# A change to a kernel

A Trainium2 kernel in raw Bass. Each change is traced through the code before it is run; then its result is given, and at the end why.

## The inputs

From the reference program:

~~~python
kernel_name = 'mk_flamingo_gated_d2_seqx_r8_2b9ef7'
~~~

The reference program's inputs, by name, type and shape:

~~~text
x: float32 [2, 512, 128]
ctx_1024: float32 [2, 77, 128]
mask_BxS2_bk0: bool [2, 77]
g_xattn: float32 [2]
g_ffn: float32 [2]
L0_xattn_Wq: float32 [128, 128]
L0_xattn_Wk: float32 [64, 128]
L0_xattn_Wv: float32 [128, 128]
L0_xattn_Wo: float32 [128, 128]
L0_xattn_lambda_q1: float32 [64]
L0_xattn_lambda_k1: float32 [64]
L0_xattn_lambda_q2: float32 [64]
L0_xattn_lambda_k2: float32 [64]
L0_ffn_Wr: float32 [128, 8]
L0_ffn_br: float32 [8]
L0_ffn_W1: float32 [8, 128, 512]
L0_ffn_b1: float32 [8, 512]
L0_ffn_W2: float32 [8, 512, 128]
L0_ffn_b2: float32 [8, 128]
L1_xattn_Wq: float32 [128, 1024]
L1_xattn_Wkv: float32 [128, 2048]
L1_xattn_Wo: float32 [1024, 128]
L1_xattn_bo: float32 [128]
L1_ffn_clip_x: float32 [1]
L1_ffn_clip_down: float32 [1]
L1_ffn_w_gate: float32 [352, 128]
L1_ffn_w_up: float32 [352, 128]
L1_ffn_w_down: float32 [128, 352]
~~~

## The kernel

This version passes the check below. Parts that the changes do not touch are left out, as marked.

~~~python
import math
from contextlib import ExitStack
import concourse.bass as bass
from concourse import mybir
F32 = mybir.dt.float32
F32R = mybir.dt.float32r
BF16 = mybir.dt.bfloat16
U8 = mybir.dt.uint8
ALU = mybir.AluOpType
ACT = mybir.ActivationFunctionType
AX = mybir.AxisListType.X
P = 128
B, N, D = 2, 512, 128
S = 77
# ... lines 15 to 17 left out
E, F = 8, 512
# ... lines 19 to 22 left out
HS = H1 * S
NB = -(-HS // P)
I = 352
# ... lines 26 to 40 left out
G3 = [(0, 3), (3, 3), (6, 2)]
# ... lines 42 to 49 left out
def build(nc, x, early, late, mask, l1w_in, ffnw_in, experts, out):
    st = ExitStack()
    with st:
# ... lines 53 to 56 left out
        ps = st.enter_context(nc.psum_tensor("ps", [P, 8, 512], F32))
# ... lines 58 to 130 left out
        kvo = sb("kvo", [P, B * NB * D])
        kv1T = kvo[:, 0:2 * NI * B * S].rearrange("p (a i s) -> p a i s", a=2, i=NI)
        kT1, vT1 = kv1T[:, 0, :, :], kv1T[:, 1, :, :]
        VO = kvo[:].rearrange("p (b j d) -> p b j d", b=B, j=NB)
# ... lines 135 to 142 left out
        PTB = [A1[:].rearrange("p b h s -> p (b h s)")[:, 0:NB * P].rearrange("p (j d) -> p j d", d=P),
               SC[:].rearrange("p b h s -> p (b h s)")[:, 0:NB * P].rearrange("p (j d) -> p j d", d=P)]
# ... lines 145 to 173 left out
        names = """x_loaded0 x_loaded1 x_loaded2 early_loaded late_loaded mask_loaded l1wa_loaded l1wb_loaded
            ffnw_loaded pool_const mask_ready dve_step pool_step
            xnb_ready b1_loaded2 lam_summed tanh_ready lam_exp tgli_ready kv0_ready kv0_evac v0_ready v0_evac vv_ready a0_ready a0_evac vv_evac
            ve_ready rstd_ready xn_ready xt_ready xt_evac xt_evac_d sc0_ready nmx0_ready exp0_ready w_ready wt_ready wt_evac
            pv_ready sq_ready rms_ready wt_evac_d x1_ready x2t_ready xhi_ready xlo_ready xt2_evac
            logit_ready lgsub_ready lgexp_ready gate_ready gt_ready gt_evac gt_stored
            prep_ready pevac_a pevac_d usum_ready u_ready urow_evac row_added
            acct_ready x2_ready xb_ready vo_ready vo_evac
            wmx_ready wqf_ready wgu_ready wgu_evac wq_ready wq_evac sd_evac
            x1t_ready x1t_evac sc1_ready sc1_masked nmx1_ready exp1_ready pr_ready pt_ready pt_evac pv1_ready x3_ready
            xmx_ready xmxa_ready sxi_ready qf_a qf_d qt_ready q_ready gu_ready sl_ready h_ready hmx_ready hmxa_ready
            shi_ready hqf_ready hqf_ready_p hqb_ready dn_ready o_ready out_ready out_stored
            raw_loaded0 raw_loaded1 b1_loaded wr0_loaded b1t_ready b1_evac b1_stored g_loaded0 g_loaded1 g_loaded2
            w1_folded b1_placed whi_ready w1_split w2_split wr_ready up_done hi_ready lo_ready down_done y_mul y_done""".split()
        s = {n: sem(n) for n in names}
# ... lines 189 to 195 stand in the diff
        GB = 3
        GTB = [7, 3]
        ACCB = [6, 0]
        SIDE = [6, 7]
        def adds(k):
            return k - k // E
        def same_bank(k):
            return max((j for j in range(k) if YB[j] == YB[k]), default=-1)
# ... lines 204 to 213 stand in the diff
        VOU = [(b, j0, nj) for b in range(B) for j0, nj in ((0, 4), (4, 4), (8, 2))]
        GUB = 2
        XMB, HMB = 7, 0
        HQ_DVE, HQ_POOL = 0, 4
        def prep_copies(unit, copy):
            kind, n0, cnt, par, bank = unit
            if kind in ("kT", "vT"):
                dst = (kT1 if kind == "kT" else vT1)[:, n0:n0 + cnt, :]
                return copy(dst.rearrange("p i d -> p (i d)"), ps[:, bank, 0:cnt * B * S], 1.0)
            src = ps[:, bank, 0:cnt * B * S].rearrange("p (i b s) -> p i b s", b=B, s=S)
            dst = A1[:] if kind == "A" else VOT[:].rearrange("p b (h s) -> p b h s", s=S)
            dst = dst.rearrange("p b (i two) s -> p i two b s", two=2)[:, n0:n0 + cnt, par, :, :]
            return copy(dst, src, DH ** -0.5 if kind == "A" else 1.0)
        def part_of(n):
            return range(0, 4) if n == 0 else range(4, NB)
        block = st.enter_context(nc.Block())
        @block.sync
        def _(eng):
# ... lines 232 to 243 left out
            def load_gates(k):
                half, e = divmod(k, E)
                if k >= 3:
                    eng.wait_ge(s["y_mul"], k - 2)
# ... lines 248 to 257 left out
                              s["b1_loaded"], 16)
            eng.dma_start(l1w[:, 0:2 * INNER], l1w_in[:, 0:2 * INNER]).then_inc(s["l1wa_loaded"], 16)
            eng.dma_start(xs[:, 4:5, :], xv[:, 0, 2:3, :]).then_inc(s["x_loaded2"], 16)
            eng.dma_start(xs[:, 5:8, :], xv[:, 1, 0:3, :]).then_inc(s["x_loaded2"], 16)
            late_w0 = late_at["wr"][0]
            eng.dma_start(wr0[:], late[0:1, late_w0:late_w0 + E].broadcast_to([P, E])).then_inc(s["wr0_loaded"], 16)
            load_expert(1)
            eng.dma_start(mask_u8[:].rearrange("p b s -> p (b s)"), mask).then_inc(s["mask_loaded"], 16)
            eng.dma_start(l1w[:, 2 * INNER:], l1w_in[:, 2 * INNER:]).then_inc(s["l1wb_loaded"], 16)
            eng.wait_ge(s["b1_evac"], 1)
            eng.dma_start(b1_dram, b1rows[:]).then_inc(s["b1_stored"], 16)
            eng.wait_ge(s["b1_stored"], 16)
            for e0, n, row in B1[1:]:
# ... lines 271 to 277 stand in the diff
            for k in range(3):
                load_gates(k)
            load_expert(4)
            load_expert(5)
            load_gates(3)
            load_expert(6)
            load_gates(4)
            load_expert(7)
            for k in range(5, E):
                load_gates(k)
            store_gates(1)
            for k in range(E, 2 * E):
                load_gates(k)
# ... lines 291 to 298 left out
        def _(eng):
# ... lines 300 to 307 left out
            def inv_rms(c):
                t0, t1 = CH_T0[c], CH_T0[c] + 2
                eng.wait_ge(s["sq_ready"], c + 1)
                step(eng.tensor_scalar(ms[:, t0:t1], ss[:, t0:t1], 1.0 / D, EPS, ALU.mult, ALU.add))
                eng.tensor_tensor(rms[:, t0:t1], ms[:, t0:t1], mhalf[:, t0:t1], ALU.pow).then_inc(s["rms_ready"], 1)
# ... lines 313 to 334 left out
            inv_rms(0)
            low1(0)
            inv_rms(1)
            inv_root(3, 0, 2)
            inv_root(4, 2, 4)
            eng.wait_ge(s["xn_ready"], 4)
            low2(0)
            fold_rows(1)
            inv_root(5, 4, 8)
            low1(1)
            low2(1)
            eng.wait_ge(s["mask_loaded"], 16)
            step(eng.tensor_scalar(maskadd[:], mask_u8[:], -1.0, -NEG, ALU.add, ALU.mult))
            eng.affine_select(out=maskadd[:], in_=maskadd[:], compare_op=ALU.is_ge, fill=NEG,
                              base=(N // P - 1) * P + CAUSAL - 1, pattern=[[0, B], [-1, S]],
# ... lines 350 to 364 stand in the diff
                w = D if c < 6 else I
                last = eng.tensor_scalar(wqf[:, c * D:c * D + w], wf_raw[:, c * D:c * D + w], winv[:, c:c + 1],
                                         MAGIC, ALU.mult, ALU.add)
            last.then_inc(s["wqf_ready"], 1)
            inv_root(8, 0, 2)
            eng.wait_ge(s["urow_evac"], 1)
            step(eng.tensor_tensor(urow[:], urow[:], tbo[:].unsqueeze(1).broadcast_to([P, B, D]), ALU.add))
            eng.wait_ge(s["x2_ready"], 2)
            for b, t0, t1 in ((0, 2, 4), (0, 4, 5), (1, 5, 8)):
                eng.tensor_tensor(xs[:, t0:t1, :], xs[:, t0:t1, :], urow[:, b, :].unsqueeze(1).broadcast_to([P, t1 - t0, D]),
                                  ALU.add).then_inc(s["row_added"], 1)
            def add_y(k):
                eng.wait_ge(s["y_mul"], k + 1)
# ... lines 378 to 392 left out
        def _(eng):
# ... lines 394 to 398 left out
            def exps(c):
                eng.wait_ge(s["nmx0_ready"], c + 1)
                for j in range(2):
                    for h in range(2):
                        i = 2 * (CH_T0[c] + j) + h
                        last = eng.activation(E0[:, CH_T0[c] + j, h, :], ps[:, PVB[c], (2 * j + h) * S:(2 * j + h + 1) * S],
                                              ACT.Exp, bias=nmx0[:, i:i + 1], accum_out=se0[:, i:i + 1])
                last.then_inc(s["exp0_ready"], 1)
            def wt_evac(c):
                bank = c if c < 2 else PVB[c]
                eng.wait_ge(s["wt_ready"], c + 1)
                t0 = CH_T0[c] % HTILE
                eng.activation(wT[:, t0:t0 + 2, :].rearrange("p t d -> p (t d)"), ps[0:S, bank, 0:2 * P], ACT.Copy).then_inc(
                    s["wt_evac"], 1)
            def squares(c):
                eng.wait_ge(s["pv_ready"], c + 1)
                for j in range(2):
                    t = CH_T0[c] + j
                    last = eng.activation(xn[:, t, :], ps[:, PVB[c], 2 * j * D:(2 * j + 1) * D], ACT.Square,
                                          accum_out=ss[:, t:t + 1])
                last.then_inc(s["sq_ready"], 1)
# ... lines 420 to 432 left out
            def prep_evac(u):
                eng.wait_ge(s["prep_ready"], u + 1)
                prep_copies(PREP[u], copy).then_inc(s["pevac_a"], 1)
            def high_input(c):
                eng.wait_ge(s["x2t_ready"], c + 1)
                eng.activation(xhi[:, 256 * c:256 * (c + 1)], ps[:, X2B[c], X2C[c]:X2C[c] + 256], ACT.Copy).then_inc(s["xhi_ready"], 1)
            def input_copy(c):
                eng.wait_ge(s["xlo_ready"], c + 1)
                copy(xT[:, 256 * c:256 * (c + 1)], ps[:, X2B[c], X2C[c]:X2C[c] + 256], 1.0).then_inc(s["xt2_evac"], 1)
# ... lines 442 to 447 left out
            def context_sum(b):
                eng.wait_ge(s["pevac_a"], on_act(len(PREP) - 1))
# ... lines 450 to 453 left out
            def vo_evac(v):
                b, j0, nj = VOU[v]
                eng.wait_ge(s["vo_ready"], v + 1)
                full = min(nj, HS // P - j0)
                last = copy(VO[:, b, j0:j0 + full, :].rearrange("p j d -> p (j d)"), ps[:, SIDE[v % 2], 0:full * P], 1.0)
                if full < nj:
                    w = HS % P
                    last = copy(VO[0:w, b, j0 + full, :], ps[0:w, SIDE[v % 2], full * P:(full + 1) * P], 1.0)
                last.then_inc(s["vo_evac"], 1)
# ... lines 463 to 466 left out
            def wgu_evac(n):
                eng.wait_ge(s["wgu_ready"], n + 1)
                eng.activation(wguT[:, n, :, :].rearrange("p t d -> p (t d)"), ps[:, SIDE[n], 0:IT * P], ACT.Copy,
                               bias=-MAGIC).then_inc(s["wgu_evac"], 1)
# ... lines 471 to 476 left out
            def exps1(b, h0, h1):
                for h in range(h0, h1):
                    if h in [g0 for g0, nh in HG]:
                        eng.wait_ge(s["nmx1_ready"], 3 * b + [g0 for g0, nh in HG].index(h) + 1)
                    last = eng.activation(PR[:, b, h * S:(h + 1) * S], SC[:, b, h, :], ACT.Exp, bias=nmx1[:, b, h:h + 1],
                                          accum_out=se1[:, b, h:h + 1])
                if h1 == H1:
                    last.then_inc(s["exp1_ready"], 1)
            def probs_evac(b):
# ... lines 486 to 491 left out
                copy(dst[0:w, 9, :], ps[0:w, SCB[2], P:2 * P], 1.0).then_inc(s["pt_evac"], 1)
# ... lines 493 to 505 left out
            exps(0)
            eng.wait_ge(s["b1t_ready"], 1)
            eng.activation(b1rows[:], ps[0:E * FT, 2, 2 * P:3 * P], ACT.Copy).then_inc(s["b1_evac"], 1)
            exps(1)
# ... lines 510 to 512 left out
            eng.wait_ge(s["tgli_ready"], 1)
            eng.activation(VV[:, :, 1, :], vvp[:, :, 1, :], ACT.Copy, scale=tgli[0:S, :]).then_inc(s["vv_evac"], 1)
            place_b1(0)
            squares(0)
            wt_evac(1)
            high1(0)
            squares(1)
            prep_evac(1)
            prep_evac(2)
            high2(0)
            prep_evac(N_A)
            prep_evac(N_A + 1)
# ... lines 525 to 533 stand in the diff
                    eng.wait_ge(s["down_done"], n - 3)
                eng.activation(hhi[:, n % 4, :], ps[:, UPB[n % 3], :], ACT.Relu).then_inc(s["hi_ready"], 1)
                if n == 1:
                    router_exp(0)
                if n in (0, 5, 8, 11, 14, 17, 20):
                    place_b1(max((n + 1) // 3, 1))
                    high1(max((n + 1) // 3, 1))
# ... lines 541 to 593 stand in the diff
            for u in range(2 * IT):
                half, it = divmod(u, IT)
                rows = P if it < 2 else ILAST
                eng.wait_ge(s["gu_ready"], u + 1)
                if u >= 2:
                    eng.wait_ge(s["h_ready"], u - 1)
                eng.activation(sl[0:rows, u % 2, :], ps[0:rows, 2 * (u % 3) + GUB, :], ACT.Silu,
                               scale=gsx[0:rows, it:it + 1]).then_inc(s["sl_ready"], 1)
            eng.wait_ge(s["shi_ready"], 1)
            for u in range(2 * IT):
                if u not in (HQ_DVE, HQ_POOL):
                    half, it = divmod(u, IT)
# ... lines 606 to 612 left out
        def _(eng):
# ... lines 614 to 624 left out
            def scores(c):
# ... lines 626 to 634 left out
            def weights_transposed(c):
                bank = c if c < 2 else PVB[c]
                eng.wait_ge(s["w_ready"], c + 1)
                for j in range(2):
                    last = tr(ps[0:S, bank, j * P:(j + 1) * P], Wt[:, CH_T0[c] + j, :])
                last.then_inc(s["wt_ready"], 1)
            def attend(c):
                if c == 0:
                    eng.wait_ge(s["wt_evac_d"], 1)
                else:
                    eng.wait_ge(s["wt_evac"], c)
                for j in range(2):
                    t = CH_T0[c] + j
                    last = mm(ps[:, PVB[c], 2 * j * P:2 * (j + 1) * P], wT[:, t % HTILE, :],
                              VV[:, BATCH[t], :, :].rearrange("s a d -> s (a d)"))
                last.then_inc(s["pv_ready"], 1)
            def input_transposes(c):
                eng.wait_ge(s["xn_ready"], 3 + c)
# ... lines 653 to 659 stand in the diff
                    last = tr(ps[:, X2B[c], X2C[c] + j * P:X2C[c] + (j + 1) * P], xn[:, CH_T0[c] + j, :])
                last.then_inc(s["x2t_ready"], 1)
            def product(u, m):
                kind, n0, cnt, par, bank = PREP[u]
                rows, i = slice(par * DH, (par + 1) * DH), n0 + m
                dst = ps[:, bank, m * B * S:(m + 1) * B * S]
                if kind in ("kT", "vT"):
                    o = (INNER if kind == "vT" else 0) + i * P
                    done = mm(dst, wkv1_sb[:, o:o + P], ctxT)
                elif kind == "A":
                    done = mm(dst, wq1T[rows, i, :], kT1[rows, i, :])
                else:
                    done = mm(dst, wo1_sb[rows, i, :], vT1[rows, i, :])
                if m == cnt - 1:
                    done.then_inc(s["prep_ready"], 1)
            def prep_keys(u):
                if u == 0:
                    eng.wait_ge(s["l1wa_loaded"], 16)
                if u == 2:
                    eng.wait_ge(s["pevac_d"], 1)
                for m in range(PREP[u][2]):
                    product(u, m)
            def prep_pair(u):
                if u < N_VT:
# ... lines 684 to 690 stand in the diff
                    eng.wait_ge(s["x1_ready"], 4)
                for m in range(PREP[u][2]):
                    product(u, m)
                    product(u + 1, m)
# ... lines 695 to 703 stand in the diff
                eng.wait_ge(s["xt2_evac"], 2 * half + 2)
                eng.wait_ge(s["wr_ready"], 1)
                if half == 0:
                    eng.wait_ge(s["x1_ready"], 1)
                for j in range(HTILE):
                    t = half * HTILE + j
                    last = mm(ps[:, GB, j * E:(j + 1) * E], xT[:, t * P:(t + 1) * P], wr_sb[:])
                last.then_inc(s["logit_ready"], 1)
            def gates_transposed(half):
                eng.wait_ge(s["gate_ready"], half + 1)
                for j in range(HTILE):
                    last = tr(ps[0:E, GTB[half], j * P:(j + 1) * P], gate[:, half * HTILE + j, :])
                last.then_inc(s["gt_ready"], 1)
            def vo(v):
                b, j0, nj = VOU[v]
                eng.wait_ge(s["pevac_a"], on_act(len(PREP) - 1))
                if v >= 2:
                    eng.wait_ge(s["vo_evac"], v - 1)
                for m in range(nj):
                    w = min(P, HS - (j0 + m) * P)
                    last = tr(ps[0:w, SIDE[v % 2], m * P:(m + 1) * P], VOT[:, b, (j0 + m) * P:(j0 + m) * P + w])
                last.then_inc(s["vo_ready"], 1)
            def wgu_transposed(n):
                eng.wait_ge(s["wqf_ready"], 1)
                eng.wait_ge(s["vo_evac"], len(VOU) - 1 + n)
                for t in range(IT):
                    c = n * IT + t
                    last = tr(ps[:, SIDE[n], t * P:(t + 1) * P], wqf[:, c * D:(c + 1) * D])
                last.then_inc(s["wgu_ready"], 1)
            def wd_transposed():
                eng.wait_ge(s["wgu_evac"], 1)
# ... lines 735 to 738 left out
            def context_rows():
                eng.wait_ge(s["usum_ready"], B)
                eng.wait_ge(s["wgu_evac"], 2)
                for b in range(B):
                    last = spread(ps[:, SIDE[1], b * P:(b + 1) * P], usum[:, b:b + 1])
                last.then_inc(s["u_ready"], 1)
            def scores1(b, gi):
# ... lines 746 to 764 left out
            def attend1(b, j0, j1):
                eng.wait_ge(s["pt_evac"], b + 1)
                for j in range(j0, j1):
                    w = min(P, HS - j * P)
                    last = mm(ps[:, SCB[2], (2 + b) * P:(3 + b) * P], PTB[b][0:w, j, :], VO[0:w, b, j, :], j == 0, j == NB - 1)
                if j1 == NB:
                    last.then_inc(s["pv1_ready"], 1)
# ... lines 772 to 781 left out
            scores(0)
# ... lines 783 to 785 left out
            scores(1)
            eng.wait_ge(s["v0_evac"], 1)
            for b in range(B):
                last = mm(ps[0:S, 5, b * 256 + P:b * 256 + 2 * P], kv0T[:, 1, b * S:(b + 1) * S], woT)
            last.then_inc(s["vv_ready"], 1)
            eng.wait_ge(s["late_loaded"], 16)
            tr(ps[0:E * FT, 2, 2 * P:3 * P], b1T).then_inc(s["b1t_ready"], 1)
            weights_transposed(0)
            prep_keys(0)
            eng.wait_ge(s["vv_evac"], 1)
            attend(0)
            weights_transposed(1)
            prep_keys(1)
            attend(1)
            prep_keys(2)
# ... lines 801 to 807 stand in the diff
                    eng.wait_ge(s["whi_ready"], 2 * e + 1)
                if n == half * E * FT:
                    eng.wait_ge(s["xlo_ready"], 2 * half + 2)
                if n == 0:
                    eng.wait_ge(s["pevac_a"], on_act(N_A + 3))
                if n == 2:
                    eng.wait_ge(s["xt2_evac"], 2)
                if n >= 3:
                    eng.wait_ge(s["lo_ready"], n - 2)
                wh, wl = w1hi[:, e, ft * P:(ft + 1) * P], w1lo[:, e, ft * P:(ft + 1) * P]
                t = slice(half * HT, (half + 1) * HT)
                dst = ps[:, UPB[n % 3], :]
                mm(dst, wh, xhi[:, t], True, False)
                mm(dst, wh, xlo[:, t], False, False)
                if half == 0 and ft == 0:
                    eng.wait_ge(s["w1_split"], e + 1)
                mm(dst, wl, xhi[:, t], False, True).then_inc(s["up_done"], 1)
            def down(n):
                half, e, ft = tile_of(n)
                k = half * E + e
                if ft == 0:
                    if half == 0:
# ... lines 830 to 835 stand in the diff
                mm(dst, wh, hhi[:, n % 4, :], ft == 0, False)
                mm(dst, wh, hlo[:, n % 4, :], False, False)
                mm(dst, wl, hhi[:, n % 4, :], False, ft == FT - 1).then_inc(s["down_done"], 1)
            for n in range(TILES):
                up(n)
                if n >= LAG:
                    down(n - LAG)
# ... lines 843 to 906 stand in the diff
            eng.wait_ge(s["y_done"], adds(2 * E - 2))
            eng.wait_ge(s["x3_ready"], B)
            for t in range(HTILE):
                mm(ps[:, ACCB[t // 2] + t % 2, 0:P], acc[:, t * P:(t + 1) * P], ident[:], True, False)
            for t in range(HTILE):
                if t % 2 == 0:
                    eng.wait_ge(s["y_mul"], 2 * E + t // 2)
                last = mm(ps[:, ACCB[t // 2] + t % 2, 0:P], ytmp[:, (2 * E - 1) % 2, t * P:(t + 1) * P], ident[:], False, True)
                if t % 2 == 1:
                    last.then_inc(s["acct_ready"], 1)
            eng.wait_ge(s["x3_ready"], B)
            eng.wait_ge(s["xmx_ready"], 1)
# ... lines 919 to 926 left out
            eng.wait_ge(s["wgu_evac"], 2)
# ... lines 928 to 948 left out
        def _(eng):
# ... lines 950 to 956 left out
            def norm_stats(t0, t1):
                for j in range(t0, t1):
                    last = eng.bn_stats(stats[:, j, :], xs[:, j, :])
                after(step(last))
                for j in range(t0, t1):
                    last = eng.bn_aggr(mv[:, j, :], stats[:, j, :])
                after(step(last))
                eng.tensor_scalar(ve[:, t0:t1], mv[:, t0:t1, 1], EPS, None, ALU.add).then_inc(s["ve_ready"], 1)
            def normalise(n, t0, t1):
                eng.wait_ge(s["rstd_ready"], n)
                for j in range(t0, t1):
                    last = eng.tensor_scalar(xn[:, j, :], xs[:, j, :], mv[:, j, 0:1], rstd[:, j:j + 1], ALU.subtract, ALU.mult)
                return last
            def normalise_input(c):
                t0 = CH_T0[c]
                eng.memset(xn[:, t0:t0 + 2, 0:1], 1.0)
                eng.wait_ge(s["rstd_ready"], 3 + c if c < 2 else 4 + c)
                for j in range(2):
                    t = t0 + j
                    last = eng.scalar_tensor_tensor(xn[:, t, 1:], xs[:, t, 1:], mv[:, t, 0:1],
                                                    rstd[:, t:t + 1].broadcast_to([P, D - 1]), ALU.subtract, ALU.mult)
                last.then_inc(s["xn_ready"], 1)
# ... lines 979 to 982 left out
            def prep_evac(u):
                eng.wait_ge(s["prep_ready"], u + 1)
                prep_copies(PREP[u], copy).then_inc(s["pevac_d"], 1)
            def row_max(c):
                eng.wait_ge(s["sc0_ready"], c + 1)
                eng.tensor_reduce(nmx0[:, 4 * c:4 * c + 4], ps[:, PVB[c], 0:4 * S].rearrange("p (h s) -> p h s", s=S), AX,
                                  ALU.max, negate=True).then_inc(s["nmx0_ready"], 1)
            def weights(c):
                t0 = CH_T0[c]
                eng.wait_ge(s["exp0_ready"], c + 1)
                n = step(eng.reciprocal(rc0[:, 2 * t0:2 * t0 + 4], se0[:, 2 * t0:2 * t0 + 4]))
                after(n)
                ev = E0[:, t0:t0 + 2, :, :].rearrange("p t h s -> p (t h) s")
                after(step(eng.tensor_tensor(ev, ev, rc0[:, 2 * t0:2 * t0 + 4].unsqueeze(2).broadcast_to([P, 4, S]), ALU.mult)))
                eng.scalar_tensor_tensor(Wt[:, t0:t0 + 2, :], E0[:, t0:t0 + 2, 1, :], nlam[:],
                                         E0[:, t0:t0 + 2, 0, :], ALU.mult, ALU.add).then_inc(s["w_ready"], 1)
            def residual1(c):
                eng.wait_ge(s["rms_ready"], c + 1)
                for j in range(2):
                    t = CH_T0[c] + j
                    last = eng.scalar_tensor_tensor(xs[:, t, :], ps[:, PVB[c], (2 * j + 1) * P:2 * (j + 1) * P], rms[:, t:t + 1],
                                                    xs[:, t, :], ALU.mult, ALU.add)
                last.then_inc(s["x1_ready"], 1)
            def stats1(c):
                eng.wait_ge(s["x1_ready"], c + 1)
                norm_stats(CH_T0[c], CH_T0[c] + 2)
            def low_input(c):
                t = slice(256 * c, 256 * (c + 1))
                eng.wait_ge(s["xhi_ready"], c + 1)
                eng.tensor_tensor(xlo[:, t], ps[:, X2B[c], X2C[c]:X2C[c] + 256], xhi[:, t].bitcast(F32), ALU.subtract).then_inc(
                    s["xlo_ready"], 1)
            pk = pr[:].unsqueeze(2).broadcast_to([P, HTILE, E, E])
            pe_ = pr[:].unsqueeze(3).broadcast_to([P, HTILE, E, E])
            def router(half, part):
# ... lines 1017 to 1046 left out
            def gated(k):
# ... lines 1048 to 1054 left out
                for t in (slice(0, HT),) if k < 2 * E - 1 else (slice(0, HT // 2), slice(HT // 2, HT)):
                    eng.scalar_tensor_tensor(acc[:, t] if e == 0 else ytmp[:, k % 2, t], ps[:, YB[k], t], b2T[:, e:e + 1],
                                             G[:, k % 3, t], ALU.add, ALU.mult).then_inc(s["y_mul"], 1)
            def add_y(k):
                eng.wait_ge(s["y_mul"], k + 1)
# ... lines 1060 to 1062 left out
            def masked(b, gi):
                h0, nh = HG[gi]
                g = 3 * b + gi + 1
                eng.wait_ge(s["sc1_ready"], g)
                eng.tensor_tensor(SC[:, b, h0:h0 + nh, :], ps[:, SCB[gi], 0:nh * S].rearrange("p (h s) -> p h s", s=S),
                                  maskadd[:, b, :].unsqueeze(1).broadcast_to([P, nh, S]), ALU.add).then_inc(s["sc1_masked"], 1)
                eng.wait_ge(s["sc1_masked"], g)
                eng.tensor_reduce(nmx1[:, b, h0:h0 + nh], SC[:, b, h0:h0 + nh, :], AX, ALU.max, negate=True).then_inc(
                    s["nmx1_ready"], 1)
            def normalised_probs(b, part):
                if part == 0:
                    eng.wait_ge(s["exp1_ready"], b + 1)
                    after(step(eng.reciprocal(rc1[:, b, :], se1[:, b, :])))
                h0 = part * H1 // 2
                prv = PR[:, b, :].rearrange("p (h s) -> p h s", s=S)[:, h0:h0 + H1 // 2, :]
                eng.tensor_tensor(prv, prv, rc1[:, b, h0:h0 + H1 // 2].unsqueeze(2).broadcast_to([P, H1 // 2, S]),
                                  ALU.mult).then_inc(s["pr_ready"], 1)
# ... lines 1080 to 1084 left out
            norm_stats(0, 2)
            normalise(1, 0, 2).then_inc(s["xn_ready"], 1)
            eng.wait_ge(s["x_loaded1"], 16)
            norm_stats(2, 4)
# ... lines 1089 to 1091 left out
            normalise(2, 2, 4).then_inc(s["xn_ready"], 1)
            eng.wait_ge(s["xt_ready"], 2)
            eng.tensor_copy(xT[:, 256:512], ps[:, 1, 0:256]).then_inc(s["xt_evac_d"], 1)
            row_max(0)
# ... lines 1096 to 1100 left out
            row_max(1)
            weights(0)
            eng.wait_ge(s["wt_ready"], 1)
            eng.tensor_copy(wT[:, 0:2, :].rearrange("p t d -> p (t d)"), ps[0:S, 0, 0:2 * P]).then_inc(s["wt_evac_d"], 1)
            weights(1)
            prep_evac(0)
            eng.tensor_scalar(sig127[:], gth[:, 4:6], 0.5 / QMAX, 0.5 / QMAX, ALU.mult, ALU.add)
            tbo_step = step(eng.tensor_scalar(tbo[:], bo_bc, gth[:, 1:2], None, ALU.mult))
            residual1(0)
            stats1(0)
            residual1(1)
            normalise_input(0)
            stats1(1)
            low_input(0)
            normalise_input(1)
            eng.wait_ge(s["wr0_loaded"], 16)
# ... lines 1117 to 1122 stand in the diff
                                         ALU.max, ALU.subtract).then_inc(s["lo_ready"], 1)
# ... lines 1124 to 1160 stand in the diff
                    eng.scalar_tensor_tensor(xs[:, 2:4, :], ps[:, GB, 2 * P:4 * P].rearrange("p (t d) -> p t d", d=D),
                                             gth[:, 2:3], xs[:, 2:4, :], ALU.mult, ALU.add).then_inc(s["x2_ready"], 1)
                    eng.wait_ge(s["x2_ready"], 1)
                    norm_stats(0, 2)
# ... lines 1165 to 1191 stand in the diff
                    norm_stats(0, 2)
                    gated(2 * E - 2)
            add_y(2 * E - 2)
            gated(2 * E - 1)
            eng.wait_ge(s["row_added"], 3)
            for i, t0 in enumerate((4, 6)):
                eng.wait_ge(s["acct_ready"], 2 + i)
                eng.scalar_tensor_tensor(xs[:, t0:t0 + 2, :], ps[:, ACCB[i]:ACCB[i] + 2, 0:P], gth[:, 2:3], xs[:, t0:t0 + 2, :], ALU.mult, ALU.add).then_inc(s["xb_ready"], 1)
                eng.wait_ge(s["xb_ready"], i + 1)
                norm_stats(t0, t0 + 2)
                if i == 0:
                    normalise(10, 0, 2)
            after(step(normalise(11, 4, 6)))
            eng.tensor_reduce(xmx[:, 0:1], xn[:, 0:6, :], mybir.AxisListType.XY, ALU.max, apply_absolute_value=True).then_inc(
                s["xmx_ready"], 1)
            after(step(normalise(12, 6, 8)))
# ... lines 1208 to 1313 left out
~~~

## The check

Each version is built for the chip and then run in the instruction-level simulator with its race detector on. The run must end, and the outputs must be finite and agree with the reference within bounds. A version can fail by a data race, a semaphore race, a deadlock, NaN or inf, wrong values, a read of memory that it has not written, or a refusal by the build. The simulator fills memory that was never written with NaN and refuses most reads of bytes that still belong to an earlier tile. The race detector takes semaphore waits and drains, with what follows from them, as order. Queue order serves between TensorE's matmuls and transposes, except in the row-tile case below; on another engine it does not order a compute instruction's write after an earlier compute instruction's read, whatever the distance. It also counts as data races, when nothing orders them, two engines on one PSUM bank and 32-partition quadrant, reads included; two matmuls from different row tiles of one tiling mode into one bank and quadrant; and two Pool instructions in which different Q7 cores both read or both write the same 16 partitions, the cores being counted from each operand's start partition. A wait on an engine's compute instruction covers its earlier compute instructions. Most reads of SBUF or PSUM bytes last written under another tensor's name are refused, padding included.

## Change 1, to the kernel above

~~~diff
--- before.py
+++ after.py
@@ -189,7 +189,7 @@
         TILES = 2 * E * FT
         LAG = 3
         UPB = [0, 1, 2]
-        YB = [4, 5] * 8
+        YB = [4, 5, 3] + [4, 5] * 7
         X2B = [5, 2, 3, 3]
         X2C = [0, 0, 0, 2 * P]
         PVB = [3, 4, 6, 7]
@@ -204,10 +204,12 @@
         def tile_of(n):
             return n // (E * FT), n // FT % E, n % FT
         PREP = ([("kT", a, n, 0, 6 + u % 2) for u, (a, n) in enumerate(G3)]
-                + [("A", a, n, par, (6, 0, 6)[u] + par) for u, (a, n) in enumerate(G3) for par in range(2)]
-                + [("vT", a, n, 0, 3) for a, n in G3]
+                + [("A", a, n, par, 6 * (u == 0) + par) for u, (a, n) in enumerate(G3[:2]) for par in range(2)]
+                + [("vT", a, n, 0, 6 + u) for u, (a, n) in enumerate(G3[:2])]
+                + [("A", a, n, par, 6 + par) for a, n in G3[2:] for par in range(2)]
+                + [("vT", a, n, 0, 3) for a, n in G3[2:]]
                 + [("VOT", a, n, par, SIDE[par]) for a, n in G3 for par in range(2)])
-        N_A, N_VT, N_VOT = len(G3), 3 * len(G3), 4 * len(G3)
+        N_A, N_VT, N_A2, N_VT2, N_VOT = 3, 7, 9, 11, 12
         def on_act(u):
             return u
         SCB = [7, 6, 3]
@@ -271,7 +273,7 @@
                 eng.dma_start(row[:, 0:n * F], b1_dram[FT * e0:FT * (e0 + n), :].rearrange("(a f) p -> a (f p)", a=1)).then_inc(
                     s["b1_loaded2"], 16)
             load_expert(2)
-            eng.wait_ge(s["prep_ready"], N_VT)
+            eng.wait_ge(s["prep_ready"], N_VT2)
             eng.dma_start(wf_raw, ffnw_in).then_inc(s["ffnw_loaded"], 16)
             load_expert(3)
             store_gates(0)
@@ -350,15 +352,14 @@
                               channel_multiplier=1).then_inc(s["mask_ready"], 1)
             for e in range(2, E):
                 fold_rows(e)
-                if e == 6:
-                    inv_rms(3)
                 low1(e)
-                if e == 6:
+                if e == 7:
                     inv_root(6, 4, 6)
                 low2(e)
-                if e == 5:
+                if e == 6:
                     inv_rms(2)
-                if e == 6:
+                    inv_rms(3)
+                if e == 7:
                     inv_root(7, 6, 8)
             eng.wait_ge(s["wmx_ready"], 1)
             for c in range(7):
@@ -525,9 +526,11 @@
             high_input(0)
             prep_evac(N_A + 2)
             prep_evac(N_A + 3)
+            prep_evac(N_VT)
             high_input(1)
             input_copy(0)
             input_copy(1)
+            prep_evac(N_VT + 1)
             for n in range(TILES):
                 eng.wait_ge(s["up_done"], n + 1)
                 if n >= 4:
@@ -541,53 +544,53 @@
                 if n in (1, 6, 9, 12, 15, 18, 21):
                     high2(max(n // 3, 1))
                 if n == 3:
-                    prep_evac(N_A + 4)
-                    prep_evac(N_A + 5)
-                if n == 5:
+                    prep_evac(N_A2)
+                    prep_evac(N_A2 + 1)
+                if n == 6:
                     xt_evac(2, 3, HT, HT)
-                if n == 6:
+                if n == 7:
                     gates_evac(0)
-                if n in (8, 9):
-                    exps(n - 6)
-                if n in (10, 12, 14):
-                    prep_evac(N_VT + (n - 10) // 2)
-                if n in (13, 14):
-                    wt_evac(n - 11)
+                if n in (10, 11):
+                    exps(n - 8)
+                if n == 9:
+                    prep_evac(N_VT2)
                 if n in (16, 17):
-                    squares(n - 14)
-                if n in (21, 23, 25):
+                    wt_evac(n - 14)
+                if n in (18, 19):
+                    squares(n - 16)
+                if n in (23, 25, 27):
                     for u in range(2):
-                        prep_evac(N_VOT + n - 21 + u)
-                if n in (24, 27):
-                    high_input(2 + (n - 24) // 3)
-                if n in (25, 28):
-                    input_copy(2 + (n - 25) // 3)
-                if n == 26:
+                        prep_evac(N_VOT + n - 23 + u)
+                if n in (26, 29):
+                    high_input(2 + (n - 26) // 3)
+                if n in (27, 30):
+                    input_copy(2 + (n - 27) // 3)
+                if n == 28:
                     context_sum(0)
-                if n == 30:
+                if n == 32:
                     router_exp(1)
-                if n == 31:
+                if n == 33:
                     context_sum(1)
-                if n in (27, 28, 29, 30, 32, 33):
-                    vo_evac((27, 28, 29, 30, 32, 33).index(n))
-                if n == 34:
+                if n in (29, 30, 31, 32, 34, 35):
+                    vo_evac((29, 30, 31, 32, 34, 35).index(n))
+                if n == 36:
                     gates_evac(1)
-                if n in (34, 35):
-                    wgu_evac(n - 34)
-                if n == 37:
+                if n in (36, 37):
+                    wgu_evac(n - 36)
+                if n == 39:
                     wd_evac()
-                if n == 38:
+                if n == 40:
                     row_evac()
-                if n == 41:
+                if n == 42:
                     eng.wait_ge(s["x1t_ready"], 1)
                     eng.activation(xT[:, 0:2 * P], ps[:, SIDE[0], 0:2 * P], ACT.Copy).then_inc(s["x1t_evac"], 1)
-                if 43 <= n <= 45:
-                    exps1(0, (0, 5, 10)[n - 43], (5, 10, 16)[n - 43])
-                if 46 <= n <= 48:
-                    exps1(1, (0, 5, 10)[n - 46], (5, 10, 16)[n - 46])
-                if n == 52:
+                if 44 <= n <= 46:
+                    exps1(0, (0, 5, 10)[n - 44], (5, 10, 16)[n - 44])
+                if 47 <= n <= 49:
+                    exps1(1, (0, 5, 10)[n - 47], (5, 10, 16)[n - 47])
+                if n == 55:
                     probs_evac(0)
-                if n == 58:
+                if n == 59:
                     probs_evac(1)
             eng.wait_ge(s["sxi_ready"], 1)
             eng.activation(xn[:, 4:8, :], xn[:, 4:8, :], ACT.Copy, scale=sxi[:], bias=MAGIC).then_inc(s["qf_a"], 1)
@@ -653,7 +656,7 @@
                 if c == 1:
                     eng.wait_ge(s["b1_evac"], 1)
                 if c == 2:
-                    eng.wait_ge(s["pevac_a"], on_act(N_VOT - 1))
+                    eng.wait_ge(s["y_mul"], 3)
                 if c == 3:
                     eng.wait_ge(s["xt2_evac"], 3)
                 for j in range(2):
@@ -684,7 +687,7 @@
                     eng.wait_ge(s["pevac_a"], on_act(N_A - 1))
                 if u == N_A + 2:
                     eng.wait_ge(s["wt_evac"], 1)
-                if u in (N_A + 4, N_VOT + 2, N_VOT + 4):
+                if u in (N_A2, N_VOT + 2, N_VOT + 4):
                     eng.wait_ge(s["pevac_a"], on_act(u - 1))
                 if u == N_VOT:
                     eng.wait_ge(s["pevac_a"], on_act(u - 1))
@@ -695,9 +698,10 @@
             def prep_values(u):
                 if u == N_VT:
                     eng.wait_ge(s["l1wb_loaded"], 16)
+                if u < N_VT2:
+                    eng.wait_ge(s["pevac_a"], on_act(N_A + u - N_VT))
+                else:
                     eng.wait_ge(s["xt_evac"], 2)
-                else:
-                    eng.wait_ge(s["pevac_a"], on_act(u - 1))
                 for m in range(PREP[u][2]):
                     product(u, m)
             def logits(half):
@@ -801,7 +805,9 @@
             prep_pair(N_A)
             prep_pair(N_A + 2)
             input_transposes(0)
+            prep_values(N_VT)
             input_transposes(1)
+            prep_values(N_VT + 1)
             def up(n):
                 half, e, ft = tile_of(n)
                 if half == 0 and ft == 0:
@@ -830,6 +836,8 @@
                         eng.wait_ge(s["w2_split"], e + 1)
                     if same_bank(k) >= 0:
                         eng.wait_ge(s["y_mul"], same_bank(k) + 1)
+                    if k == 2:
+                        eng.wait_ge(s["pevac_a"], on_act(N_VOT - 1))
                 wh, wl = w2hi[:, e, ft * D:(ft + 1) * D], w2lo[:, e, ft * D:(ft + 1) * D]
                 dst = ps[:, YB[k], :]
                 eng.wait_ge(s["lo_ready"], n + 1)
@@ -843,64 +851,63 @@
                 if n == 0:
                     logits(0)
                 if n == 2:
-                    prep_pair(N_A + 4)
-                if n == 4:
+                    prep_pair(N_A2)
+                if n == 5:
                     eng.wait_ge(s["lgsub_ready"], 1)
                     first_transposes("xnb_ready", 1, 3, HTILE, NTILE)
-                if n == 5:
-                    eng.wait_ge(s["pevac_a"], on_act(N_VT - 1))
+                if n == 6:
+                    eng.wait_ge(s["pevac_a"], on_act(N_VT2 - 1))
                     gates_transposed(0)
-                if n == 6:
+                if n == 7:
                     eng.wait_ge(s["xt_evac"], 2)
-                if n == 7:
+                if n == 8:
                     eng.wait_ge(s["gt_evac"], 1)
-                if n in (6, 7):
-                    scores(n - 4)
-                if n in (9, 11, 13):
-                    prep_values(N_VT + (n - 9) // 2)
-                if n in (12, 13):
-                    weights_transposed(n - 10)
-                if n in (15, 16):
-                    attend(n - 13)
-                if n in (20, 22, 24):
-                    prep_pair(N_VOT + n - 20)
-                if n in (23, 26):
-                    input_transposes(2 + (n - 23) // 3)
-                if 26 <= n <= 31:
-                    vo(n - 26)
-                if n == 29:
+                if n in (7, 8):
+                    scores(n - 5)
+                if n == 8:
+                    prep_values(N_VT2)
+                if n in (14, 15):
+                    weights_transposed(n - 12)
+                if n in (17, 18):
+                    attend(n - 15)
+                if n in (22, 24, 26):
+                    prep_pair(N_VOT + n - 22)
+                if n in (25, 28):
+                    input_transposes(2 + (n - 25) // 3)
+                if n in (28, 29, 30, 31, 33, 34):
+                    vo((28, 29, 30, 31, 33, 34).index(n))
+                if n == 31:
                     logits(1)
-                if n == 33:
+                if n == 35:
                     gates_transposed(1)
-                if n in (33, 34):
-                    wgu_transposed(n - 33)
-                if n == 36:
+                if n in (35, 36):
+                    wgu_transposed(n - 35)
+                if n == 38:
                     wd_transposed()
+                if n == 39:
+                    context_rows()
                 if n == 37:
-                    context_rows()
                     eng.wait_ge(s["y_done"], adds(E - 1))
                     eng.wait_ge(s["gt_evac"], 2)
                     for t in range(HTILE):
                         last = tr(ps[:, GB, t * P:(t + 1) * P], acc[:, t * P:(t + 1) * P])
                     last.then_inc(s["acct_ready"], 1)
-                if n == 40:
+                if n == 41:
                     eng.wait_ge(s["xn_ready"], 7)
                     eng.wait_ge(s["sd_evac"], 1)
                     for t in range(2):
                         last = tr(ps[:, SIDE[0], t * P:(t + 1) * P], xn[:, t, :])
                     last.then_inc(s["x1t_ready"], 1)
-                if 42 <= n <= 47:
-                    scores1((n - 42) // 3, (n - 42) % 3)
-                if n in (50, 51):
-                    transposed_probs(0, n - 50)
-                if n == 53:
-                    eng.wait_ge(s["pt_evac"], 1)
+                if 43 <= n <= 48:
+                    scores1((n - 43) // 3, (n - 43) % 3)
+                if n in (53, 54):
+                    transposed_probs(0, n - 53)
+                if n == 56:
+                    attend1(0, 0, NB)
                     transposed_probs(1, 0)
-                if n == 54:
-                    attend1(0, 0, NB)
-                if n == 57:
+                if n == 58:
                     transposed_probs(1, 1)
-                if n == 60:
+                if n == 61:
                     attend1(1, 0, NB)
             for n in range(TILES - LAG, TILES):
                 down(n)
@@ -1117,6 +1124,8 @@
             after(step(eng.tensor_tensor(wr_sb[:], wr_in, wr0[:], ALU.subtract)))
             eng.tensor_copy(wr_sb[0:1, :], br_bc[0:1, :]).then_inc(s["wr_ready"], 1)
             low_input(1)
+            eng.wait_ge(s["x_loaded2"], 32)
+            norm_stats(4, 8)
             for n in range(TILES):
                 eng.wait_ge(s["hi_ready"], n + 1)
                 eng.scalar_tensor_tensor(hlo[:, n % 4, :], ps[:, UPB[n % 3], :], 0.0, hhi[:, n % 4, :].bitcast(F32),
@@ -1124,37 +1133,34 @@
                 half, e, ft = tile_of(n)
                 if n == 0:
                     router(0, 1)
-                if n == 1:
-                    eng.wait_ge(s["x_loaded2"], 32)
-                    norm_stats(4, 8)
                 if n in (1, 2, 3):
                     router(0, n + 1)
-                if n == 3:
+                if n == 1:
                     normalise(5, 4, 8).then_inc(s["xnb_ready"], 1)
-                if n in (7, 8):
-                    row_max(n - 5)
-                if n == 9:
+                if n in (8, 9):
+                    row_max(n - 6)
+                if n == 18:
                     ffn_scales()
-                if n in (10, 11):
-                    weights(n - 8)
-                if n in (10, 13):
-                    gated(n // 13)
+                if n in (11, 12):
+                    weights(n - 9)
+                if n in (13, 14):
+                    gated(n - 13)
                 if n == 15:
                     add_y(1)
-                if n in (18, 19):
-                    residual1(n - 16)
-                    stats1(n - 16)
-                if n in (16, 20, 23, 27, 31, 35):
-                    gated((16, 20, 23, 27, 31, 35).index(n) + 2)
+                if n in (20, 21):
+                    residual1(n - 18)
+                    stats1(n - 18)
+                if n in (16, 19, 23, 27, 31, 35):
+                    gated((16, 19, 23, 27, 31, 35).index(n) + 2)
                 if n in (17, 20, 24, 28, 32, 35):
                     add_y((17, 20, 24, 28, 32, 35).index(n) + 2)
-                if n in (21, 22):
-                    normalise_input(n - 19)
-                if n in (25, 28):
-                    low_input(2 + (n - 25) // 3)
-                if n in (29, 30, 31, 32):
-                    router(1, n - 28)
-                if n == 38:
+                if n in (22, 23):
+                    normalise_input(n - 20)
+                if n in (26, 29):
+                    low_input(2 + (n - 26) // 3)
+                if n in (31, 32, 33, 34):
+                    router(1, n - 30)
+                if n == 37:
                     eng.wait_ge(s["acct_ready"], 1)
                     eng.scalar_tensor_tensor(xs[:, 0:2, :], ps[:, GB, 0:2 * P].rearrange("p (t d) -> p t d", d=D), gth[:, 2:3],
                                              xs[:, 0:2, :], ALU.mult, ALU.add).then_inc(s["x2_ready"], 1)
@@ -1165,27 +1171,27 @@
                 if n == 39:
                     normalise(8, 0, 2).then_inc(s["xn_ready"], 1)
                     gated(8)
-                if n == 40:
+                if n == 41:
                     eng.wait_ge(s["xn_ready"], 7)
                     x2b = step(eng.tensor_tensor(xs[:, 0:2, :], xs[:, 0:2, :], tbo[:].unsqueeze(1).broadcast_to([P, 2, D]),
                                                  ALU.add))
                     eng.wait_ge(s["mask_ready"], 1)
-                if 42 <= n <= 47:
-                    masked((n - 42) // 3, (n - 42) % 3)
-                if n in (44, 48, 52, 56, 60):
-                    gated(E + 1 + (n - 44) // 4)
-                if n in (48, 49):
-                    normalised_probs(0, n - 48)
+                if 43 <= n <= 48:
+                    masked((n - 43) // 3, (n - 43) % 3)
+                if n in (43, 47, 51, 56, 60):
+                    gated(E + 1 + (43, 47, 51, 56, 60).index(n))
                 if n in (50, 51):
-                    normalised_probs(1, n - 50)
-                if n == 53:
+                    normalised_probs(0, n - 50)
+                if n in (52, 53):
+                    normalised_probs(1, n - 52)
+                if n == 54:
                     eng.wait_ge(s["row_added"], 1)
                     norm_stats(2, 4)
-                if n == 54:
-                    normalise(9, 2, 4)
                 if n == 56:
                     after(x2b)
                     residual3(0)
+                if n == 57:
+                    normalise(9, 2, 4)
                 if n == 62:
                     residual3(1)
                     eng.wait_ge(s["x3_ready"], B)
~~~

### Trace

1. Hunks, in order.
- YB gains bank 3 for k=2.
- PREP is reordered: units 0-2 kT; 3-6 A (banks 6,7,0,1); 7,8 vT (banks 6,7); 9,10 A (6,7); 11 vT (3); 12-17 VOT (6,7).
- The constants become 3, 7, 9, 11, 12. Sync waits prep_ready 11.
- Pool moves inv_rms(2), inv_rms(3), inv_root(6) and inv_root(7).
- ACT adds early evacuations of units 7 and 8 and shifts later slots.
- PE changes: input_transposes(2) wait, prep_pair and prep_values waits, vT moved early, down k=2 wait, shifted slots.
- DVE: norm_stats(4,8) moves before the loop, and slots shift.

2. YB has 17 entries: k=0..15 give 4,5,3,4,5,4,5,4,5,...,5,4. same_bank: k=3→0, 4→1, 5→3, 6→4, 15→13. The waits are y_mul 1, 2, 4, 5, 14. down for k=3 starts at PE n=15, and gated(0) is at DVE n=13. k=4: PE 19, gated(1) at 14. k=5: PE 23, gated(3) at 19, which needs down(15) from PE 18. k=14: PE 59 needs y_mul 13, gated(12) at DVE 56, which needs down(51) from PE 54. k=15: PE 63, gated(13) at 60. None of these closes a cycle.

3. Is pevac_a consistent with on_act(u)=u? DVE evacuates unit 0, ACT 1,2,3,4,5,6,7,8, then 9,10 at n=3, 11 at n=9, 12-17 at 23, 25, 27. The count after unit u is u, in order. prep_ready follows PE order: prep_keys, pairs 3 and 5, 7, 8, pair 9, 11, then VOT, which also matches.

4. Early banks. Unit 7 goes to bank 6 and waits on_act(3), which is unit 3's evacuation. Unit 8 goes to bank 7 and waits on_act(4). `l1wb_loaded` is waited for at unit 7, and its DMA is queued before the sync engine's b1_evac wait. ACT does high_input(0), 5, 6, 7, high_input(1), copies, 8. PE does input_transposes(0), 7, input_transposes(1), 8. No cross wait. up(0) and up(1) use banks 0,1 and wait on_act(6). prep_pair(9) waits on_act(8), freeing 6 and 7; skipping the `u < N_VT` branch costs nothing, since 8 exceeds on_act(2). Its two row halves go to separate banks.

5. Does the ffnw DMA overwrite a weight still being read? It waits prep_ready 11, units 0-10, so all kT and A units are done. The older wait covered kT and A too, with every vT unit outstanding. The layout of wf_raw is left out. The new wait covers every unit the old one did. Unit 10 is issued at PE n=2, which needs only expert 0, so load_expert(3) behind the wait is not needed for it.

6. Bank 3, first half: attend(0), then logits(0) after x1_ready 1; first transposes at n=5 after lgsub_ready; unit 11 at n=8 after xt_evac 2; down k=2 at n=11 after `on_act(N_VOT - 1)` = 11, given by ACT n=9, which needs up_done 10 and down_done 6. Then gated(2) reads at DVE 16; input_transposes(2) at PE 25 waits y_mul 3. Its second user waits xt2_evac 3 (ACT 27). logits(1) at 31 waits xt2_evac 4. Gates at 35 wait gate_ready 2 (DVE 34); acct at 37 waits gt_evac 2 (ACT 36). Each handover is by semaphore.

7. Banks 6 and 7, n=6..22. PE 6 waits pevac_a 10, covering both. gates_transposed(0) uses 7; scores(2) uses 6 at n=7; scores(3) uses 7 at n=8 after gt_evac 1 (ACT 7, needs up_done 8). row_max DVE 8,9; exps ACT 10,11; weights DVE 11,12; transposes PE 14,15; evacuation ACT 16,17; attend PE 17,18 waiting wt_evac 2 and 3; squares ACT 18,19. VOT at 22 waits pevac 11 and x1_ready 4.

8. Pool. inv_rms(2), inv_rms(3) follow low2(6), which needs high2(6), ACT 18; sq_ready 4 is ACT 19. DVE residual1(2) at 20 needs rms_ready 3. ACT n=20 high1(7) presumably needs Pool's fold_rows(7), after inv_rms(3): satisfied from ACT 19. inv_root(6) follows low1(7) (ACT 20) and stats1(2) (DVE 20); normalise_input(2) at DVE 22 waits 6. inv_root(7) follows low2(7) (ACT 21), and DVE 23 waits 7. Expert 6 loads after y_mul 1 (DVE 13), expert 7 after y_mul 2 (DVE 14), both ahead of ACT 17 and 20.

9. DVE's norm_stats(4,8) before the loop waits x_loaded2 32, both DMAs. The ve_ready order 3,4,5 is unchanged. normalise(5) at n=1 needs rstd 5: Pool passes fold_rows(1), which ACT n=0's place_b1(1) waits for. DVE n=1 is reached only after ACT n=1 posts hi_ready 2, so it is available. xn tiles 4-7 have no earlier reader shown.

10. n=22..42. VOT pairs PE 22,24,26, evacuations 23,25,27. vo at 28,29,30,31,33,34 against evacuations 29,30,31,32,34,35: vo(2) at 30 needs one, vo(5) at 34 needs four (ACT 32). wgu at 35,36 needs 5 and 6 (ACT 34,35). router(1) DVE 31-34, with router_exp(1) at ACT 32. low_input(3) at DVE 29 feeds up(32). acct: y_done 7 from DVE 35; DVE 37 reads; gated(8) overwrites acc at 39, after acct_ready. wd 38/39, rows 39/40, x1t 41/42 all pair up.

11. n=43..62. scores1 43-48, masked 43-48, exps1 44-49: ACT 46 needs at most nmx1 3, from DVE 45. exp1_ready 1 at 46, 2 at 49; probabilities DVE 50-53; PE 53,54; evacuation 55. The removed wait on pt_evac 1 before transposed_probs(1,0) is replaced: attend1(0) now comes first and begins with `eng.wait_ge(s["pt_evac"], b + 1)`. Can attend1(0)'s result in bank 3 be hit by the transposes at 58 while residual3(0) reads it? The body of transposed_probs is left out. The old order had attend1(0) at 54, residual3(0) at DVE 56 and the second transposes at 57, so slot order guarded it no better; the printed lines add no new exposure. If a wait on x3_ready stands there, DVE 56 can meet it, as pv1_ready comes from PE 56. attend1(1) at 61 needs ACT 59; residual3(1) at 62 follows.

12. normalise(9) at 57 needs Pool's ninth root, with statistics at 54. gated(12) at 56 may need Pool's add_y(10). Pool's tail is left out, but statistics still precede gated(12), so no reversal appears. ffn_scales at 18 precedes wqf, needed at PE 35.

13. Weighing: no fault was found in printed lines. The riskiest access is down k=2 writing bank 3; it is closed before by the pevac_a 11 wait, and after by `eng.wait_ge(s["y_mul"], 3)`. Residual risk lies in left-out bodies. The forecast is a pass.

Verdict before the run: it passes the check (chance of passing: 80 in 100).

### Result

The version passed the check.

## Why change 1 passed

A near version failed with a data race:

~~~text
PsumBankConflict: PSUM bank conflict (core 0): Activation READ(ps) and the earlier PE WRITE(ps) both use PSUM bank 3, partitions 0-31, and nothing orders them: the earlier instruction is PE instruction #140 and engine Activation is only synchronized with PE instructions through #131.
Prior Instruction I-950 :  PE Matmult out=[dt.float32@ps_set+1536:[[4096, 128], [1, 512]]] in=[dt.float32r@hhi_set:[[2048, 128], [1, 512]], dt.float32r@w2lo_set+1024:[[4096, 128], [1, 128]]] start_tensor_calc=False stop_tensor_calc=False tile_size=(128, 128) tile_position=(0, 0)  update:S[down_done]++1
[cut]
~~~

From that version to this one (the hunks that bear on the fault; 6 others are left out):

~~~diff
--- before.py
+++ after.py
@@ -548,38 +547,38 @@
                     prep_evac(N_A2)
                     prep_evac(N_A2 + 1)
-                if n == 5:
+                if n == 6:
                     xt_evac(2, 3, HT, HT)
-                if n == 6:
+                if n == 7:
                     gates_evac(0)
-                if n in (8, 9):
-                    exps(n - 6)
-                if n == 10:
+                if n in (10, 11):
+                    exps(n - 8)
+                if n == 9:
                     prep_evac(N_VT2)
-                if n in (13, 14):
-                    wt_evac(n - 11)
                 if n in (16, 17):
-                    squares(n - 14)
-                if n in (22, 24, 26):
+                    wt_evac(n - 14)
+                if n in (18, 19):
+                    squares(n - 16)
+                if n in (23, 25, 27):
                     for u in range(2):
-                        prep_evac(N_VOT + n - 22 + u)
-                if n in (25, 28):
-                    high_input(2 + (n - 25) // 3)
+                        prep_evac(N_VOT + n - 23 + u)
                 if n in (26, 29):
-                    input_copy(2 + (n - 26) // 3)
-                if n == 27:
+                    high_input(2 + (n - 26) // 3)
+                if n in (27, 30):
+                    input_copy(2 + (n - 27) // 3)
+                if n == 28:
                     context_sum(0)
-                if n == 31:
+                if n == 32:
                     router_exp(1)
-                if n == 32:
+                if n == 33:
                     context_sum(1)
-                if n in (28, 29, 30, 31, 33, 34):
-                    vo_evac((28, 29, 30, 31, 33, 34).index(n))
-                if n == 35:
+                if n in (29, 30, 31, 32, 34, 35):
+                    vo_evac((29, 30, 31, 32, 34, 35).index(n))
+                if n == 36:
                     gates_evac(1)
-                if n in (35, 36):
-                    wgu_evac(n - 35)
-                if n == 38:
+                if n in (36, 37):
+                    wgu_evac(n - 36)
+                if n == 39:
                     wd_evac()
-                if n == 39:
+                if n == 40:
                     row_evac()
                 if n == 42:
@@ -658,5 +657,5 @@
                     eng.wait_ge(s["b1_evac"], 1)
                 if c == 2:
-                    eng.wait_ge(s["pevac_a"], on_act(N_VOT - 1))
+                    eng.wait_ge(s["y_mul"], 3)
                 if c == 3:
                     eng.wait_ge(s["xt2_evac"], 3)
@@ -838,4 +837,6 @@
                     if same_bank(k) >= 0:
                         eng.wait_ge(s["y_mul"], same_bank(k) + 1)
+                    if k == 2:
+                        eng.wait_ge(s["pevac_a"], on_act(N_VOT - 1))
                 wh, wl = w2hi[:, e, ft * D:(ft + 1) * D], w2lo[:, e, ft * D:(ft + 1) * D]
                 dst = ps[:, YB[k], :]
@@ -852,37 +853,37 @@
                 if n == 2:
                     prep_pair(N_A2)
-                if n == 4:
+                if n == 5:
                     eng.wait_ge(s["lgsub_ready"], 1)
                     first_transposes("xnb_ready", 1, 3, HTILE, NTILE)
-                if n == 5:
+                if n == 6:
                     eng.wait_ge(s["pevac_a"], on_act(N_VT2 - 1))
                     gates_transposed(0)
-                if n == 6:
+                if n == 7:
                     eng.wait_ge(s["xt_evac"], 2)
-                if n == 7:
+                if n == 8:
                     eng.wait_ge(s["gt_evac"], 1)
-                if n in (6, 7):
-                    scores(n - 4)
-                if n == 7:
+                if n in (7, 8):
+                    scores(n - 5)
+                if n == 8:
                     prep_values(N_VT2)
-                if n in (12, 13):
-                    weights_transposed(n - 10)
-                if n in (15, 16):
-                    attend(n - 13)
-                if n in (21, 23, 25):
-                    prep_pair(N_VOT + n - 21)
-                if n in (24, 27):
-                    input_transposes(2 + (n - 24) // 3)
-                if n in (27, 28, 29, 30, 32, 33):
-                    vo((27, 28, 29, 30, 32, 33).index(n))
-                if n == 30:
+                if n in (14, 15):
+                    weights_transposed(n - 12)
+                if n in (17, 18):
+                    attend(n - 15)
+                if n in (22, 24, 26):
+                    prep_pair(N_VOT + n - 22)
+                if n in (25, 28):
+                    input_transposes(2 + (n - 25) // 3)
+                if n in (28, 29, 30, 31, 33, 34):
+                    vo((28, 29, 30, 31, 33, 34).index(n))
+                if n == 31:
                     logits(1)
-                if n == 34:
+                if n == 35:
                     gates_transposed(1)
-                if n in (34, 35):
-                    wgu_transposed(n - 34)
-                if n == 37:
+                if n in (35, 36):
+                    wgu_transposed(n - 35)
+                if n == 38:
                     wd_transposed()
-                if n == 38:
+                if n == 39:
                     context_rows()
                 if n == 37:
~~~

The most fragile place is bank 3, where `YB` now sends expert 2's first-half output. Before that, unit 11 (`vT`) is written there by `prep_values(N_VT2)` at PE n=8 and read by ACT's `prep_evac(N_VT2)` at n=9. `down(8)`, issued at PE n=11, is protected by `if k == 2:` with `eng.wait_ge(s["pevac_a"], on_act(N_VOT - 1))`, a wait for 11. The printed waits close no cycle: ACT n=9 needs `up_done` 10, `down_done` 6 and `prep_ready` 12. It also runs `high2(3)` first, whose body is left out, and the pass shows that nothing there deadlocks.

The near version had that wait in `input_transposes(2)`, at PE n=24, and not ahead of `down(8)`. Its message names a write at ps+1536, which is bank 3, with w2lo+1024, which is e=2, ft=0: the third matmul of `down(8)`. The ACT read is likely `prep_evac(N_VT2)` at n=10, known to follow only `up(10)`. If that ended at #131, `down(7)`, `up(11)` and `down(8)` add nine and reach #140.

The deciding rule is the check's, and the PSUM page has it too: two engines on one bank and quadrant need an order. Afterwards DVE's `gated(2)` reads the bank, and `input_transposes(2)` waits `y_mul` 3. `down(20)` at PE n=23 already waits `y_mul` 4. Dropping the k=2 wait alone was not run.

On a chip. No chip run of this version is shown, and a pass in the simulator leaves that open.

The trace in hindsight. The forecast was right. Step 6 decided it: it followed bank 3 from `prep_values(N_VT2)` through ACT n=9 to `down` for k=2 and closed the handover with `pevac_a` 11, the wait missing where the near version raced. Steps 11 and 12 rested on left-out bodies, `transposed_probs`, `residual3` and Pool's tail ("may need Pool's add_y(10)"); step 8 guessed at `fold_rows(7)` with "presumably". The pass settles these for the simulator's check: no deadlock and no reported bank 3 conflict.

To carry over. When an accumulator is moved into a PSUM bank that another stage still drains, check that its first matmul waits for that stage's last read; a wait placed at a later user of the bank comes too late.
